# A change to a kernel

A Trainium2 kernel in raw Bass. Each change is traced through the code before it is run; then its result is given, and at the end why.

## The inputs

From the reference program:

~~~python
kernel_name = 'mk_perceiver_d2_seqx_r2_9aad09'
~~~

The reference program's inputs, by name, type and shape:

~~~text
x: float32 [16, 64, 512]
ctx_512: float32 [16, 1601, 256]
L0_xattn_Wq: float32 [512, 512]
L0_xattn_bq: float32 [512]
L0_xattn_Wk: float32 [256, 512]
L0_xattn_bk: float32 [512]
L0_xattn_Wv: float32 [256, 512]
L0_xattn_bv: float32 [512]
L0_xattn_Wo: float32 [512, 512]
L0_xattn_bo: float32 [512]
L0_attn_W_logA: float32 [16, 1, 32]
L0_attn_b_logA: float32 [16, 1]
L0_attn_W_XBC: float32 [16, 160, 32]
L0_attn_b_XBC: float32 [16, 160]
L0_attn_W_gate: float32 [16, 32, 32]
L0_attn_b_gate: float32 [16, 32]
L0_attn_W_out: float32 [512, 512]
L0_attn_b_out: float32 [512]
L0_ffn_router_w: float32 [16, 512]
L0_ffn_router_b: float32 [16]
L0_ffn_w1: float32 [2048, 512]
L0_ffn_b1: float32 [2048]
L0_ffn_w2: float32 [512, 2048]
L0_ffn_b2: float32 [512]
L1_xattn_Wq: float32 [512, 512]
L1_xattn_bq: float32 [512]
L1_xattn_Wk: float32 [256, 512]
L1_xattn_bk: float32 [512]
L1_xattn_Wv: float32 [256, 512]
L1_xattn_bv: float32 [512]
L1_attn_Wq: float32 [512, 64]
L1_attn_Wk: float32 [512, 64]
L1_attn_Wv: float32 [512, 512]
L1_ffn_w_gate: float32 [1536, 512]
L1_ffn_w_up: float32 [1536, 512]
L1_ffn_w_down: float32 [512, 1536]
~~~

## The kernel

This version passes the check below. Parts that the changes do not touch are left out, as marked.

~~~python
from contextlib import ExitStack
import numpy as np
import concourse.bass as bass
from concourse import mybir
F32 = mybir.dt.float32
BF16 = mybir.dt.bfloat16
ALU = mybir.AluOpType
ACT = mybir.ActivationFunctionType
AX = mybir.AxisListType.X
P = 128
B, L, D = 16, 64, 512
TOK = B * L
NT = TOK // P
KD = D // P
NK, CD = 1601, 256
KC = CD // P
H, DH = 16, D // 16
NPAIR = H // 2
KTILES = [(n, min(P, NK - n)) for n in range(0, NK, P)]
CHUNKS = [(n, min(512, NK - n)) for n in range(0, NK, 512)]
NTG = 4
TGROUPS = [KTILES[4 * j:4 * j + 4] for j in range(NTG)]
QW = 401
QUARTERS = [(0, QW)] + [(QW + (QW - 1) * c, QW - 1) for c in range(3)]
NKP = 4 * QW
PTILES = [(n, min(P, NKP - n)) for n in range(0, NKP, P)]
PGROUPS = [PTILES[4 * j:4 * j + 4] for j in range(NTG)]
NROW = 4
ROWS = P // NROW
WKW = (2 * NROW - 1) * ROWS
def turned(c):
    return c * NROW // 4
EPS = 1e-5
ROUND = 12582912.0
BARRED = 1e38
FAR = -3.0e38
QMAX = 32767.0
class Kit:
    def __init__(self, nc, d, out):
        self.nc, self.d, self.out = nc, d, out
        self.used = []
        self.stats = None
        self.x = None
        self.picks = nc.dram_tensor("head_picks", (P, H * P), BF16, kind="Internal").ap()
        self.w1 = nc.dram_tensor("ffn_w1_parts", (4, P, 2, KD, 512), BF16, kind="Internal").ap()
        self.w2 = nc.dram_tensor("ffn_w2_parts", (P, 2, NB, D), BF16, kind="Internal").ap()
        self.queries = nc.dram_tensor("q_rows", (B, P // 4, 4 * 2 * KD * L), BF16, kind="Internal").ap()
        self.scratch = {n: nc.dram_tensor(f"parts_{n}", (P, 2, WCOLS), BF16, kind="Internal").ap()
                        for n in Dequant.MATRICES}
    def sb(self, ctx, name, shape, dt=F32):
        return ctx.enter_context(self.nc.sbuf_tensor(name, shape, dt))
    def ps(self, ctx, name, shape, dt=F32):
        return ctx.enter_context(self.nc.psum_tensor(name, shape, dt))
    def sem(self, ctx, name):
        self.used.append(self.nc.alloc_semaphore(name=name))
        return self.used[-1]
    def tile_stats(self, dve, x, t, done):
        dve.wait_ge(*done)
        if isinstance(t, int):
            dve.bn_stats(self.stats[:, t, :], x[:, t, :])
        else:
            dve.bn_stats(self.stats[:, bass.ds(t, 1), :].rearrange("p a n -> p (a n)"),
                         x[:, bass.ds(t, 1), :].rearrange("p a n -> p (a n)"))
    def clear_semaphores(self):
        self.nc.clear_and_free_semaphores(self.used)
        self.used = []
        self.nc.all_engine_barrier()
class Norm:
    def __init__(self, k, ctx, name, x, ident, banks, xT, loaded=None, xhat=None, split=None):
# ... lines 70 to 74 left out
        self.rstd = k.sb(ctx, name + "_rstd", [P, NT, 1])
        self.xhat = k.sb(ctx, name + "_xhat", [P, NT, D]) if xhat is None else xhat
        self.s_stats = k.sem(ctx, name + "_stats_done")
        self.small = k.sb(ctx, name + "_small", [P, 4, NT])
# ... lines 79 to 85 left out
        before = NT if self.loaded else 0
# ... lines 87 to 110 left out
    def on_tensor(self, pe):
        for t in range(NT):
            self.turn_on_tensor(pe, t)
    def turn_on_tensor(self, pe, t):
        pe.wait_ge(self.s_hat, t + 1)
        if t >= len(self.banks):
            pe.wait_ge(self.s_xT, t - len(self.banks) + 1)
        for j in range(KD):
            last = pe.transpose(self.banks[t % len(self.banks)][:, j * P:(j + 1) * P],
                                self.xhat[:, t, j * P:(j + 1) * P], self.ident[:])
        last.then_inc(self.s_turned, 1)
    def on_scalar(self, nc, act):
        self.root_on_scalar(nc, act)
        for t in range(NT):
            self.turned_on_scalar(nc, act, t)
    def root_on_scalar(self, nc, act):
        act.wait_ge(self.s_var, 1)
        nc.scalar.activation(self.small[:, 1, :], self.small[:, 0, :], ACT.Sqrt).then_inc(self.s_root, 1)
    def turned_on_scalar(self, nc, act, t):
        act.wait_ge(self.s_turned, t + 1)
        for dst in (self.xT,) if self.split is None else (self.xT, self.split[0]):
            last = nc.scalar.copy(dst[:, :, t * P:(t + 1) * P],
                                  self.banks[t % len(self.banks)][:].rearrange("p (j n) -> p j n", j=KD))
        last.then_inc(self.s_xT, 1)
    def low_on_vector(self, dve):
        for t in range(NT):
            c = slice(t * P, (t + 1) * P)
            dve.wait_ge(self.s_xT, t + 1)
            dve.tensor_tensor(self.split[1][:, :, c], self.xT[:, :, c], self.split[0][:, :, c],
                              ALU.subtract).then_inc(self.s_low, 1)
# ... lines 141 to 165 left out
def cross0_queries(k, ident, qT, wk, wv, bk):
    nc, d = k.nc, k.d
    with ExitStack() as ctx:
# ... lines 169 to 194 left out
        def _(sp):
            sp.dma_start(x[:, 0:NT // 2, :], xv[:, 0:NT // 2, :]).then_inc(s_x, 16)
            sp.dma_start(x[:, NT // 2:NT, :], xv[:, NT // 2:NT, :]).then_inc(s_x2, 16)
            sp.dma_start(wq[:], d["L0_xattn_Wq"].rearrange("(j p) n -> p j n", p=P)).then_inc(s_w, 16)
            sp.dma_start(bq[:], d["L0_xattn_bq"]).then_inc(s_w, 16)
            sp.dma_start(wkf[:], d["L0_xattn_Wk"].rearrange("(j p) n -> p j n", p=P)).then_inc(s_wkv, 16)
            sp.dma_start(wvf[:], d["L0_xattn_Wv"].rearrange("(j p) n -> p j n", p=P)).then_inc(s_wkv, 16)
            sp.dma_start(bk[:], d["L0_xattn_bk"]).then_inc(s_wkv, 16)
            sp.wait_ge(s_pick, 4)
            sp.dma_start(k.picks, picks[:].rearrange("p h n -> p (h n)")).then_inc(s_kept, 16)
            sp.wait_ge(s_wkv, 48)
            sp.wait_ge(s_kept, 16)
        @block.gpsimd
        def _(pool):
            pool.memset(picks[:], 0.0).then_inc(s_pick, 1)
            for n in range(3):
                pool.wait_ge(s_pick, n + 1)
                pool.affine_select(out=picks[:], in_=picks[:], compare_op=ALU.not_equal, fill=1.0, base=-32 * n,
                                   pattern=[[-1, H], [0, P]], channel_multiplier=1).then_inc(s_pick, 1)
        @block.vector
        def _(dve):
            norm.on_vector(dve)
# ... lines 217 to 233 left out
        def _(act):
            norm.on_scalar(nc, act)
        @block.tensor
        def _(pe):
            norm.on_tensor(pe)
            pe.wait_ge(s_w, 32)
            pe.wait_ge(norm.s_xT, NT)
            for n, (m, c) in enumerate(groups):
                if n >= 2:
                    pe.wait_ge(s_qf, n - 1)
                for j in range(KD):
                    last = pe.matmul(banks[2 + n % 2][:], wq[:, j, m * P:(m + 1) * P],
                                     xT[:, j, 512 * c:512 * c + 512], start=(j == 0), stop=(j == KD - 1))
                last.then_inc(s_q, 1)
PROJ = []
# ... lines 249 to 253 left out
NPROJ = len(PROJ)
CUTS = [0, 4, 8, 11, 15, 18, 22, 25, NPROJ]
SLICES = list(zip(CUTS[:-1], CUTS[1:]))
RING = 3
EXP_AFTER = 1
NINV = 16
NPT = len(PTILES)
NKT = NPT * P
LAST_KEYS = max(n for n in range(NPROJ) if PROJ[n][0] == "K")
LAST_USE = [max(n for n in range(NPROJ) if (PROJ[n][1] == c if PROJ[n][0] == "K" else P * PROJ[n][2] < QW * (c + 1)))
            for c in range(4)]
def batch_plan(b):
    slots = []
    for p in range(NPAIR if b < B else 3):
        steps = [("proj", n) for n in range(*SLICES[p])] if b < B - 1 else []
        if 2 <= NPAIR * b + p < NPAIR * B + 2:
            steps.append(("pv", NPAIR * b + p - 2))
        if b and p == 2:
            steps.append(("out", b - 1))
        slots.append(steps)
    return slots
PLANS = [batch_plan(b) for b in range(B + 1)]
RING_BASE = [NPROJ]
for _plan in PLANS:
    RING_BASE.append(RING_BASE[-1] + sum(1 for s in _plan for e in s if e[0] != "pv"))
def ring_events(b, p):
    g = RING_BASE[b] + sum(1 for s in PLANS[b][:p] for e in s if e[0] != "pv")
    groups = 0
    for e in PLANS[b][p]:
        if e[0] == "pv":
            yield e, None, False
        else:
            yield e, g, groups == EXP_AFTER and b < B
            g += 1
            groups += 1
def ring_number(b, n):
    return n if b == 0 else next(g for p in range(NPAIR) for e, g, _ in ring_events(b - 1, p) if e == ("proj", n))
def cross0_batches(k, ident, qT, wk, wv, bk, catT, bvT, wo):
    nc, d = k.nc, k.d
    with ExitStack() as ctx:
# ... lines 294 to 305 left out
        rinv = k.sb(ctx, "x0_rowinv", [P, NINV])
        sums = spare[:, 2 * NKT:2 * NKT + NPAIR * L].rearrange("p (a q) -> p a q", a=NPAIR)
        shares = spare[:, 2 * NKT + NPAIR * L:2 * NKT + NPAIR * L + 4 * L]
        fold = k.sb(ctx, "x0_fold", [P, 2, DH])
        zero = k.sb(ctx, "x0_zero", [P, KC])
# ... lines 311 to 323 left out
        hi_done = k.sem(ctx, "x0_hi_done")
        ring_free = k.sem(ctx, "x0_ring_free")
# ... lines 326 to 339 left out
        PAIRS = NPAIR * B
        @block.sync
        def _(sp):
            def load_chunk(b, c, ready):
                if b >= B:
                    return
                if ready is not None:
                    sp.wait_ge(clo_done, ready)
                n0, n = QUARTERS[c]
                sp.dma_start(stage[:, c % 2, :, 0:n], ctxT[:, b, :, n0:n0 + n]).then_inc(ctx_in[c % 2], 16)
            def load_queries(b, free):
                if b >= B:
                    return
                if free is not None:
                    sp.wait_ge(s_done, free)
                for r in range(4):
                    sp.dma_start(qp[32 * r:32 * r + 32, b % 2].rearrange("p a h m q -> p (a h m q)"),
                                 k.queries[b]).then_inc(qp_in[b % 2], 16)
# ... lines 358 to 372 left out
            for b in range(B):
                for p in range(NPAIR):
                    g = NPAIR * b + p
                    u = g % 2
                    sp.wait_ge(ph_done, g + 1)
# ... lines 378 to 382 left out
                    if p == 1:
                        load_chunk(b + 2, 0, 4 * b + 7)
                    if p == 2 and b:
                        load_queries(b + 1, NPAIR * b)
                    if p == 3:
                        load_chunk(b + 2, 1, 4 * b + 8)
# ... lines 389 to 394 left out
        def _(pool):
# ... lines 396 to 399 left out
            def high_part(b, c, ready):
                n = QUARTERS[c][1]
                pool.wait_ge(ctx_in[c % 2], 16 * (2 * b + (c // 2 + 1)))
                pool.wait_ge(ring_full, ready)
                pool.tensor_tensor(chi[:, :, QW * c:QW * c + n], stage[:, c % 2, :, 0:n],
                                   zero[:].unsqueeze(2).broadcast_to([P, KC, n]), ALU.add).then_inc(chi_done, 1)
            def low_part(b, c):
                n = QUARTERS[c][1]
                at = slice(QW * c, QW * c + n)
                pool.wait_ge(chi_done, 4 * b + c + 1)
                pool.tensor_tensor(clo[:, :, at], stage[:, c % 2, :, 0:n], chi[:, :, at],
                                   ALU.subtract).then_inc(clo_done, 1)
# ... lines 412 to 422 left out
            for b in range(B):
                for p in range(NPAIR):
                    g = NPAIR * b + p
                    for part, ahead, c in splits.get(p, ()):
                        if b + ahead < B:
# ... lines 428 to 437 left out
        def _(pe):
            def wait_bank(g):
                if g >= RING:
                    pe.wait_ge(ring_free, g - RING + 1)
# ... lines 442 to 458 left out
            def scores_of(b, p):
# ... lines 460 to 465 left out
                if b or p:
                    pe.wait_ge(exp_done, NPAIR * b + p)
                for i, (hq, hk) in enumerate(((0, 0), (1, 0), (0, 1))):
                    for c, (n0, w) in enumerate(QUARTERS):
# ... lines 470 to 477 left out
            def products(g):
                pp, u, vpar = g % NPAIR, g % 2, g // NPAIR % 2
                if pp == 0:
                    pe.wait_ge(ring_free, RING_BASE[g // NPAIR])
                if g:
                    pe.wait_ge(sum_done, g)
# ... lines 484 to 491 left out
            def folded(b, g):
                if b == 0:
                    pe.wait_ge(fold_set, 1)
                pe.wait_ge(sum_done, NPAIR * (b + 1))
                wait_bank(g)
                pe.wait_ge(inv_done, NPAIR * (b + 1))
                for r in range(2):
                    pe.matmul(ring[g % RING][L * r:L * r + L, 0:4 * L], fold[:].rearrange("p h d -> p (h d)"),
                              sums[:, r::2, :], start=True, stop=True)
                for n in range(4):
                    for r in range(2):
                        for h in range(2):
                            pair = (NPAIR * b + 2 * n + r) % NINV
                            rows = slice(L * r + DH * h, L * r + DH * h + DH)
                            last = pe.matmul(ring[g % RING][rows, 4 * L + L * n:4 * L + L * n + L],
                                             rinv[:, pair:pair + 1].broadcast_to([P, DH]), ident[:, L * h:L * h + L],
                                             start=True, stop=True)
                last.then_inc(ring_full, 1)
            for n in range(NPROJ):
                project(n, 0, n)
            for b, plan in enumerate(PLANS):
                for p in range(len(plan)):
                    if b < B:
                        scores_of(b, p)
                    for e, g, _ in ring_events(b, p):
                        if e[0] == "proj":
                            project(e[1], b + 1, g)
                        elif e[0] == "pv":
                            products(e[1])
                        else:
                            folded(e[1], g)
        @block.scalar
        def _(act):
            def project_hi(n, par, g):
                kind, c, m = PROJ[n]
                act.wait_ge(ring_full, g + 1)
                if kind == "K":
                    n0, w = QW * c, QUARTERS[c][1]
                    nc.scalar.activation(kT[:, par, 0, m, n0:n0 + w], ring[g % RING][:, 0:w], ACT.Identity,
                                         bias=bk[:, KD * turned(c) + m:KD * turned(c) + m + 1]).then_inc(hi_done, 1)
                else:
                    kw = PTILES[m][1]
                    nc.scalar.copy(v[0:kw, par, m, :, 0, :],
                                   ring[g % RING][0:kw, :].rearrange("p (h d) -> p h d", h=H)).then_inc(hi_done, 1)
            def exps(g):
                act.wait_ge(max_done, g + 1)
                if g >= 2:
                    act.wait_ge(pl_done, g - 1)
                nc.scalar.activation(prob[:, g % 2, :].rearrange("p (c n) -> p c n", n=QW), scores, ACT.Exp,
                                     bias=nmax[:, g % 2:g % 2 + 1],
                                     accum_out=rsum[:, g % NINV:g % NINV + 1]).then_inc(exp_done, 1)
            def biased(b, g):
                act.wait_ge(ring_free, g + 1)
                for n in range(4):
                    tile = catT[:, n, L * b:L * b + L]
                    nc.scalar.activation(tile, tile, ACT.Identity, bias=bvT[:, n:n + 1])
            shifted = []
            def high(g):
                act.wait_ge(exp_done, g + 1)
                if g >= 2:
                    act.wait_ge(th_in[g % 2], 16 * (g // 2))
                elif g == 0:
                    act.wait_ge(set_ph, 4)
                nc.scalar.copy(ph[:, g % 2, 0, 0:NKP], prob[:, g % 2, :]).then_inc(ph_done, 1)
            for n in range(NPROJ):
                project_hi(n, 0, n)
            for b, plan in enumerate(PLANS):
                for p in range(len(plan)):
                    pair = NPAIR * b + p
                    while shifted:
                        biased(*shifted.pop())
                    todo = [exps, high] if b < B else []
                    seen = 0
                    for e, g, vector in ring_events(b, p):
                        if g is None:
                            continue
                        if seen == EXP_AFTER and todo:
                            todo.pop(0)(pair)
                        elif seen == EXP_AFTER + 2 and todo:
                            todo.pop(0)(pair)
                        seen += 1
                        if e[0] == "out":
                            act.wait_ge(hi_done, g)
                            act.wait_ge(ring_full, g + 1)
                            nc.scalar.copy(shares, ring[g % RING][:, 4 * L:8 * L]).then_inc(hi_done, 1)
                            shifted.append((e[1], g))
                            continue
                        if vector:
                            continue
                        act.wait_ge(hi_done, g)
                        project_hi(e[1], 1 - b % 2, g)
                    for do in todo:
                        do(pair)
            biased(*shifted.pop())
        @block.vector
        def _(dve):
            def split_chunk(b, c):
                n = QUARTERS[c][1]
                dve.wait_ge(ctx_in[c % 2], 16 * (2 * b + (c // 2 + 1)))
                dve.tensor_copy(chi[:, :, QW * c:QW * c + n], stage[:, c % 2, :, 0:n]).then_inc(chi_done, 1)
            def project_hi(n, par, g):
                kind, c, m = PROJ[n]
                dve.wait_ge(ring_full, g + 1)
                if kind == "K":
                    n0, w = QW * c, QUARTERS[c][1]
                    dve.tensor_scalar(kT[:, par, 0, m, n0:n0 + w], ring[g % RING][:, 0:w],
                                      bk[:, KD * turned(c) + m:KD * turned(c) + m + 1], None, ALU.add).then_inc(hi_done, 1)
                else:
                    kw = PTILES[m][1]
                    dve.tensor_copy(v[0:kw, par, m, :, 0, :],
                                    ring[g % RING][0:kw, :].rearrange("p (h d) -> p h d", h=H)).then_inc(hi_done, 1)
            def project_lo(n, par, g):
                kind, c, m = PROJ[n]
                dve.wait_ge(hi_done, g + 1)
                if kind == "K":
                    n0, w = QW * c, QUARTERS[c][1]
                    dve.scalar_tensor_tensor(
                        kT[:, par, 1, m, n0:n0 + w], ring[g % RING][:, 0:w],
                        bk[:, KD * turned(c) + m:KD * turned(c) + m + 1],
                        kT[:, par, 0, m, n0:n0 + w], ALU.add, ALU.subtract).then_inc(ring_free, 1)
                else:
                    kw = PTILES[m][1]
                    dve.tensor_tensor(v[0:kw, par, m, :, 1, :],
                                      ring[g % RING][0:kw, :].rearrange("p (h d) -> p h d", h=H),
                                      v[0:kw, par, m, :, 0, :], ALU.subtract).then_inc(ring_free, 1)
            def inverse(g):
                dve.wait_ge(exp_done, g + 1)
                dve.reciprocal(rinv[:, g % NINV:g % NINV + 1], rsum[:, g % NINV:g % NINV + 1]).then_inc(inv_done, 1)
            def summed(g):
                dve.wait_ge(pv_done, g + 1)
                dve.tensor_reduce(sums[:, g % NPAIR, :], pv[:, 0:2 * L].rearrange("p (s q) -> p q s", s=2), AX,
                                  ALU.add).then_inc(sum_done, 1)
            half = ident[:].rearrange("p (h s d) -> p h s d", h=2, s=2)
            dve.tensor_tensor(fold[:], half[:, :, 0, :], half[:, :, 1, :], ALU.add).then_inc(fold_set, 1)
            for c in range(1, 4):
                dve.memset(score[:, 512 * c + QW - 1:512 * c + QW], FAR).then_inc(set_pad, 1)
            dve.wait_ge(set_pad, 3)
            dve.wait_ge(set_done, 3)
            split_chunk(0, 0)
            split_chunk(0, 1)
            for n in range(NPROJ):
                if n in (4, 11):
                    split_chunk(0, 2 if n == 4 else 3)
                project_lo(n, 0, n)
            for b, plan in enumerate(PLANS):
                for p in range(len(plan)):
                    pair = NPAIR * b + p
                    if b < B:
                        dve.wait_ge(s_done, pair + 1)
                        dve.tensor_reduce(nmax[:, pair % 2:pair % 2 + 1], scores, mybir.AxisListType.XY, ALU.max,
                                          negate=True).then_inc(max_done, 1)
                    if 3 <= pair:
                        summed(pair - 3)
                    for e, g, vector in ring_events(b, p):
                        if e[0] == "proj":
                            if vector:
                                project_hi(e[1], 1 - b % 2, g)
                            project_lo(e[1], 1 - b % 2, g)
                        elif e[0] == "out":
                            dve.wait_ge(hi_done, g + 1)
                            dve.tensor_tensor(catT[:, :, L * e[1]:L * e[1] + L],
                                              ring[g % RING][:, 0:4 * L].rearrange("p (n q) -> p n q", n=4),
                                              shares.rearrange("p (n q) -> p n q", n=4), ALU.mult).then_inc(ring_free, 1)
                    if b < B:
                        inverse(pair)
def load_x_again(k, sp, x, s_in):
    sp.dma_start(x[:], k.d["x"].rearrange("(t p) n -> p t n", p=P)).then_inc(s_in, 16)
def cross0_output(k, x, catT, wo):
    nc, d = k.nc, k.d
    NB_O = 8
    with ExitStack() as ctx:
        bo = k.sb(ctx, "o0_bo", [P, D])
        banks = [k.ps(ctx, f"o0_bank{n}", [P, 512]) for n in range(8)]
        s_in = k.sem(ctx, "o0_in")
        s_x = k.sem(ctx, "o0_x")
        s_sum = k.sem(ctx, "o0_sum")
        s_out = k.sem(ctx, "o0_out")
        block = ctx.enter_context(nc.Block())
        @block.sync
        def _(sp):
            load_x_again(k, sp, x, s_in)
            sp.dma_start(bo[:], d["L0_xattn_bo"].partition_broadcast(P)).then_inc(s_in, 16)
            sp.wait_ge(s_in, 32)
        @block.tensor
        def _(pe):
            for t in range(NT):
                if t >= NB_O:
                    pe.wait_ge(s_out, t - NB_O + 1)
                for i in range(4):
                    last = pe.matmul(banks[t % NB_O][:], catT[:, i, t * P:(t + 1) * P], wo[:, i, :],
                                     start=(i == 0), stop=(i == 3))
                last.then_inc(s_sum, 1)
        @block.vector
        def _(dve):
            dve.wait_ge(s_in, 32)
            for t in range(NT):
                dve.tensor_tensor(x[:, t, :], x[:, t, :], bo[:], ALU.add).then_inc(s_x, 1)
            for t in range(NT):
                dve.wait_ge(s_x, t + 1)
                dve.wait_ge(s_sum, t + 1)
                dve.tensor_tensor(x[:, t, :], x[:, t, :], banks[t % NB_O][:], ALU.add).then_inc(s_out, 1)
                k.tile_stats(dve, x, t, (s_out, t + 1))
NS = 64
XA = P + 4
SETS = (6, 0, 2)
def state_space(k, ident, tri, x):
    nc, d = k.nc, k.d
    with ExitStack() as ctx:
        xT = k.sb(ctx, "m_xT", [P, KD, TOK])
        wB = k.sb(ctx, "m_wB", [P, KD, NS])
        wC = k.sb(ctx, "m_wC", [P, KD, NS])
        wXA = k.sb(ctx, "m_wXA", [P, KD, XA])
        wG = k.sb(ctx, "m_wG", [P, KD, P])
        wO = k.sb(ctx, "m_wO", [P, KD, D])
        bB = k.sb(ctx, "m_bB", [P, 2, NPAIR])
        bC = k.sb(ctx, "m_bC", [P, 2, NPAIR])
        bG = k.sb(ctx, "m_bG", [P, KD])
        bX = k.sb(ctx, "m_bX", [P, D])
        bA = k.sb(ctx, "m_bA", [P, H])
        bO = k.sb(ctx, "m_bO", [P, D])
        part_rows = slice(0, 64 + H)
        sel3 = k.sb(ctx, "m_sel3", [P, H, P], BF16)
        bT = k.sb(ctx, "m_bT", [P, NPAIR, TOK])
        cT = k.sb(ctx, "m_cT", [P, NPAIR, TOK])
        xn = k.sb(ctx, "m_xn", [P, NT, D])
        xb = k.sb(ctx, "m_xb", [P, 2, D])
        gT = k.sb(ctx, "m_gT", [P, KD, TOK])
        la3 = k.sb(ctx, "m_la", [P, NT, 64 + H])
        la = k.sb(ctx, "m_la_sum", [P, NT, H])
        cum3 = k.sb(ctx, "m_cum3", [P, TOK], BF16)
        minus3 = k.sb(ctx, "m_minus3", [P, TOK], BF16)
        ident_b = k.sb(ctx, "m_ident_b", [P, P], BF16)
        barred = k.sb(ctx, "m_barred", [P, 4, P], BF16)
        rest = k.sb(ctx, "m_cum_rest", [P, TOK])
        middle = k.sb(ctx, "m_cum_middle", [P, TOK], BF16)
        decay = k.sb(ctx, "m_decay", [P, 2, 2, 4, P])
        dec = decay[:, 1]
        mix = k.sb(ctx, "m_mix", [P, 2, 4, P])
        two = [k.ps(ctx, f"m_banks{n}", [P, 1024]) for n in range(4)]
        banks = [two[n // 2][:, 512 * (n % 2):512 * (n % 2) + 512] for n in range(8)]
        spare = xT[:].rearrange("p j n -> p (j n)")
        fw = spare[:, 0:2048].rearrange("p (u n) -> p u n", u=2)
        fw_parts = spare[:, 2048:4096].bitcast(BF16).rearrange("p (u h n) -> p u h n", u=2, h=2)
        zero = k.sb(ctx, "m_zero_col", [P, 1])
        s_fw = [k.sem(ctx, f"m_fw_in{n}") for n in range(2)]
        s_fhi = k.sem(ctx, "m_fw_high")
        s_flo = k.sem(ctx, "m_fw_low")
        s_fout = [k.sem(ctx, f"m_fw_out{n}") for n in range(2)]
        s_zero = k.sem(ctx, "m_zero")
        s_sel3 = k.sem(ctx, "m_sel3_in")
        s_w = k.sem(ctx, "m_w_in")
        s_b = k.sem(ctx, "m_b_in")
        s_p = k.sem(ctx, "m_p_full")
        s_pf = k.sem(ctx, "m_p_free")
        s_x = k.sem(ctx, "m_x_full")
        s_xb = k.sem(ctx, "m_xb_done")
        s_xn = k.sem(ctx, "m_xn_done")
        s_g = k.sem(ctx, "m_g_full")
        s_gT = k.sem(ctx, "m_gT_done")
        s_la = k.sem(ctx, "m_la_done")
        s_la3 = k.sem(ctx, "m_la3_done")
        s_c = k.sem(ctx, "m_cum_full")
        s_bar = k.sem(ctx, "m_bar_done")
        s_cumT = k.sem(ctx, "m_cumT_done")
        s_r = k.sem(ctx, "m_r_full")
        s_dec = k.sem(ctx, "m_dec_done")
        s_mix = k.sem(ctx, "m_mix_done")
        s_y = k.sem(ctx, "m_y_full")
        s_yg = k.sem(ctx, "m_yg_done")
        s_o = k.sem(ctx, "m_o_full")
        s_xo = k.sem(ctx, "m_xo")
        s_out = k.sem(ctx, "m_out")
        norm = Norm(k, ctx, "m", x, ident, banks[0:2], xT)
        yg = norm.xhat[:].rearrange("p t n -> p (t n)").rearrange("p (g n) -> p g n", g=KD)
        block = ctx.enter_context(nc.Block())
        steps = [(w, g, c) for w in range(2) for g in range(KD) for c in range(2)]
        units = [(t, g) for t in range(NT) for g in range(KD)]
        GATE_FROM = len(steps) - 2 * KD
        def projected(t):
            return two[1 + t % 2][:].rearrange("p (b n) -> p b n", b=2)[:, :, 0:2 * XA].rearrange(
                "p b (g n) -> p b g n", g=2)
        @block.gpsimd
        def _(pool):
            pool.memset(la3[:], 0.0).then_inc(s_zero, 1)
            pool.memset(zero[:], 0.0).then_inc(s_zero, 1)
            pool.wait_ge(s_zero, 2)
            pool.wait_ge(s_xo, NT)
            for i in range(16):
# ... lines 780 to 803 left out
            def load_part(i):
                if i >= 2:
                    sp.wait_ge(s_flo, i - 1)
                if i < 8:
                    src = d["L0_ffn_w1"].rearrange("(j p) n -> p j n", p=P)[:, i // 2, 1024 * (i % 2):1024 * (i % 2) + 1024]
                    sp.dma_start(fw[:, i % 2], src).then_inc(s_fw[i % 2], 16)
                else:
                    src = d["L0_ffn_w2"].rearrange("(j p) n -> p j n", p=P)[:, 2 * (i - 8):2 * (i - 8) + 2, :]
                    sp.dma_start(fw[:, i % 2].rearrange("p (j n) -> p j n", j=2), src).then_inc(s_fw[i % 2], 16)
# ... lines 813 to 830 left out
            def inputs(t):
                pe.wait_ge(norm.s_xT, t + 1)
                if t >= 2:
                    pe.wait_ge(s_xb, t - 1)
                    pe.wait_ge(s_la, t - 1)
                for g in range(KD):
                    last = pe.matmul(banks[2 + 2 * (t % 2) + g // 2][:, XA * (g % 2):XA * (g % 2) + XA],
                                     xT[:, g, t * P:(t + 1) * P], wXA[:, g, :], start=True, stop=True)
                last.then_inc(s_x, 1)
# ... lines 840 to 846 left out
            def gate(n):
                if n >= 2:
                    pe.wait_ge(s_gT, n - 1)
                pe.matmul(banks[4 + n % 2], wG[:, n // 2, :], xT[:, n // 2, 512 * (n % 2):512 * (n % 2) + 512],
                          start=True, stop=True).then_inc(s_g, 1)
# ... lines 852 to 878 left out
            def products(n):
                t, g = units[n]
                pe.wait_ge(s_mix, n + 1)
                if n == 0:
                    pe.wait_ge(s_xn, NT)
                if n >= 2:
                    pe.wait_ge(s_yg, n - 1)
                for a in range(4):
                    last = pe.matmul(banks[6 + n % 2][32 * a:32 * a + 32, 0:P],
                                     xn[:, t, P * g + 32 * a:P * g + 32 * a + 32], mix[:, n % 2, a, :],
                                     start=True, stop=True)
                last.then_inc(s_y, 1)
# ... lines 891 to 921 left out
        def _(act):
            def inputs(t):
                act.wait_ge(s_xb, t + 1)
                nc.scalar.activation(xn[:, t, :], xb[:, t % 2, :], ACT.Silu).then_inc(s_xn, 1)
# ... lines 926 to 938 left out
            for n in range(len(units)):
# ... lines 940 to 942 left out
                nc.scalar.activation(dec[:, n % 2], banks[n % 2][:].rearrange("p (a i) -> p a i", a=4), ACT.Exp,
                                     scale=-1.0).then_inc(s_dec, 1)
        @block.vector
        def _(dve):
            norm.on_vector(dve)
# ... lines 948 to 984 left out
            def gated(n):
                t, g = units[n]
                dve.wait_ge(s_y, n + 1)
                dve.tensor_tensor(yg[:, g, t * P:(t + 1) * P], banks[6 + n % 2][:, 0:P],
                                  gT[:, g, t * P:(t + 1) * P], ALU.mult).then_inc(s_yg, 1)
            def mixed(n):
                dve.wait_ge(s_dec, n + 1)
                dve.wait_ge(s_r, 2 * (n + 1))
                if n >= 2:
                    dve.wait_ge(s_y, n - 1)
                for r in range(2):
                    last = dve.tensor_tensor(mix[:, n % 2, r::2, :], dec[:, n % 2, r::2, :],
                                             banks[2 + 2 * (n % 2) + r][:, 0:2 * P].rearrange("p (a i) -> p a i", a=2),
                                             ALU.mult)
                last.then_inc(s_mix, 1)
# ... lines 1000 to 1010 left out
TERMS = ((0, 0), (1, 0), (0, 1))
NB, BW = 16, 128
TOPK = NB // 4
def block_ffn(k, ident, x):
    nc, d = k.nc, k.d
    with ExitStack() as ctx:
# ... lines 1017 to 1065 left out
        SECOND = 10
        @block.sync
        def _(sp):
            sp.dma_start(rw[:], d["L0_ffn_router_w"].rearrange("(j p) n -> p j n", p=P)).then_inc(s_in, 16)
            sp.dma_start(rb[:], d["L0_ffn_router_b"].partition_broadcast(P)).then_inc(s_in, 16)
            sp.dma_start(b1[:], d["L0_ffn_b1"]).then_inc(s_in, 16)
            sp.dma_start(b2[:], d["L0_ffn_b2"].partition_broadcast(P)).then_inc(s_in, 16)
            sp.dma_start(sel[:].rearrange("p h n -> p (h n)"), k.picks[0:NB]).then_inc(s_in, 16)
            for q in range(4):
                sp.dma_start(w1[:, q].rearrange("p h j n -> p (h j n)"),
                             k.w1[q].rearrange("p h j n -> p (h j n)")).then_inc(w1_in[q], 16)
            sp.dma_start(w2[:].rearrange("p h j n -> p (h j n)"), k.w2.rearrange("p h j n -> p (h j n)")).then_inc(w2_in, 16)
            dq.on_sync(sp)
            sp.wait_ge(s_in, 80)
# ... lines 1080 to 1094 left out
        def _(pe):
            def routed(t):
                pe.wait_ge(norm.s_xT, t + 1)
                for j in range(KD):
                    last = pe.matmul(banks[2 + 4 * (t // 4)][:, NB * (t % 4):NB * (t % 4) + NB], xT[:, j, t * P:(t + 1) * P], rw[:, j, :],
                                     start=(j == 0), stop=(j == KD - 1))
                if t % 4 == 3:
                    last.then_inc(s_r, 1)
# ... lines 1103 to 1109 left out
            def hidden(n):
                blk, c = groups[n]
                if c == 0 and blk % 4 == 0:
                    pe.wait_ge(w1_in[blk // 4], 16)
                if blk == 0:
# ... lines 1115 to 1117 left out
                for i, (hw, hx) in enumerate(TERMS):
                    for j in range(KD):
                        last = pe.matmul(banks[3 + n % 3][:], w1[:, blk // 4, hw, j, blk % 4 * BW:blk % 4 * BW + BW],
                                         xs[:, hx, j, 512 * c:512 * c + 512],
                                         start=(i == 0 and j == 0), stop=(i == 2 and j == KD - 1))
                last.then_inc(s_h, 1)
            def masks(n):
                blk, c = groups[n]
                if n >= 2:
                    pe.wait_ge(s_masked, n - 1)
                pe.matmul(banks[6 + n % 2][:], sel[:, blk, :], maskT[:, 512 * c:512 * c + 512],
                          start=True, stop=True).then_inc(s_mt, 1)
            def turned_masks(c):
                pe.wait_ge(s_v[c], 12)
                for t in range(4):
                    last = pe.transpose(banks[c][0:NB, P * t:P * t + P], mask[:, 4 * c + t, :], ident[:])
                last.then_inc(s_mtt, 1)
# ... lines 1135 to 1153 left out
            for t in range(NT):
                if t >= 2:
                    pe.wait_ge(s_out, t - 1)
                for i, (hh, hw) in enumerate(TERMS):
                    for j in range(NB):
                        last = pe.matmul(banks[t % 2][:], h[:, hh, j, t * P:(t + 1) * P], w2[:, hw, j, :],
                                         start=(i == 0 and j == 0), stop=(i == 2 and j == NB - 1))
                    if i == 2:
                        last.then_inc(s_y, 1)
# ... lines 1163 to 1165 left out
        def _(act):
            def high(n):
                blk, c = groups[n]
                act.wait_ge(s_masked, n + 1)
                nc.scalar.copy(h[:, 0, blk, 512 * c:512 * c + 512], masked[:, n % 2, :]).then_inc(s_hhi, 1)
# ... lines 1171 to 1186 left out
            for i in range(dq.count):
                if dq.turn_at(i) >= len(groups) - 1:
                    dq.high_on_scalar(act, i)
        @block.vector
        def _(dve):
            norm.on_vector(dve)
# ... lines 1193 to 1196 left out
            def tiles(c):
                return slice(4 * c, 4 * c + 4)
            def wide(a):
                return a.unsqueeze(2).broadcast_to([P, 4, NB])
# ... lines 1201 to 1215 left out
            def compared(c):
                p = prob[:, tiles(c), :]
                dve.wait_ge(s_v[c], 6)
                dve.tensor_tensor(beats[:, 0], p.unsqueeze(2).broadcast_to([P, 4, NB, NB]),
                                  p.unsqueeze(3).broadcast_to([P, 4, NB, NB]), ALU.is_ge).then_inc(s_v[c], 1)
            def below(c):
                dve.wait_ge(s_v[c], 7)
                dve.tensor_tensor(beats[:, 1], beats[:, 0], lower[:].unsqueeze(1).broadcast_to([P, 4, NB, NB]),
                                  ALU.mult).then_inc(s_v[c], 1)
            def beaten(c):
                dve.wait_ge(s_v[c], 8)
                dve.tensor_reduce(rank[:, 0, tiles(c), :], beats[:, 1], AX, ALU.add).then_inc(s_v[c], 1)
            def beating(c):
                dve.wait_ge(s_v[c], 8)
                dve.tensor_reduce(rank[:, 1, tiles(c), :], beats[:, 1].rearrange("p t i j -> p t j i"), AX,
                                  ALU.add).then_inc(s_v[c], 1)
            def masked_of(c):
                dve.wait_ge(s_v[c], 10)
                dve.tensor_tensor(rank[:, 2, tiles(c), :], rank[:, 0, tiles(c), :], rank[:, 1, tiles(c), :],
                                  ALU.subtract).then_inc(s_v[c], 1)
                dve.wait_ge(s_v[c], 11)
                dve.wait_ge(s_order, 1)
                dve.scalar_tensor_tensor(mask[:, tiles(c), :], rank[:, 2, tiles(c), :], float(NB - 1 - TOPK),
                                         order[:].broadcast_to([P, 4, NB]), ALU.add, ALU.is_lt).then_inc(s_v[c], 1)
            def turned_mask(c):
                dve.wait_ge(s_mtt, c + 1)
                dve.tensor_copy(maskT[:, 512 * c:512 * c + 512], banks[c][0:NB, :]).then_inc(s_mtc, 1)
# ... lines 1243 to 1250 left out
            for n, (blk, c) in enumerate(groups):
# ... lines 1252 to 1267 left out
                elif n == SECOND:
                    turned_mask(1)
                elif n >= NB and n - NB < NT:
                    dve.tensor_tensor(x[:, n - NB, :], x[:, n - NB, :], b2[:], ALU.add).then_inc(s_xo, 1)
                for i in dq.turns(n - 1):
# ... lines 1273 to 1287 left out
def cross1(k, ident, x):
    nc, d = k.nc, k.d
    with ExitStack() as ctx:
        qk = k.sb(ctx, "y_qk", [P, NT, KC, P])
        cq = k.sb(ctx, "y_cq", [1, TOK])
        cT = k.sb(ctx, "y_ctxT", [P, 2, 2, KC, NK])
        cn = k.sb(ctx, "y_ctx", [P, 2, 2, len(KTILES), CD])
        cT_in = [k.sem(ctx, f"y_ctxT_in{n}") for n in range(2)]
        cn_in = [k.sem(ctx, f"y_ctx_in{n}") for n in range(2)]
        cross1_queries(k, ident, x, qk, cq, cT, cT_in, cn, cn_in)
        cross1_batches(k, ident, x, qk, cq, cT, cT_in, cn, cn_in)
def cross1_queries(k, ident, x, qk, cq, cT, cT_in, cn, cn_in):
    nc, d = k.nc, k.d
    with ExitStack() as ctx:
# ... lines 1302 to 1362 left out
        def _(act):
            norm.on_scalar(nc, act)
        @block.vector
        def _(dve):
            norm.on_vector(dve)
# ... lines 1368 to 1381 left out
def cross1_batches(k, ident, x, qk, cq, cT, cT_in, cn, cn_in):
    nc, d = k.nc, k.d
    with ExitStack() as ctx:
# ... lines 1385 to 1414 left out
        def _(sp):
            def load(u, par, ready):
                one = isinstance(u, int)
                if ready is not None:
                    sp.wait_ge(s_s, ready)
                if not one:
                    sp.dma_start(qs[:, par], qk[:, bass.ds(u, 1)].rearrange("p a j q -> p (a j) q")).then_inc(qs_in[par], 16)
                for s in () if one else range(2):
                    src = ctxT[:, bass.ds(2 * u + s, 1)].rearrange("p a j n -> p (a j) n")
                    sp.dma_start(cT[:, par, s], src).then_inc(cT_in[par], 16)
                if ready is not None:
                    sp.wait_ge(s_pv, ready)
                sp.dma_start(cqs[:, par:par + 1],
# ... lines 1428 to 1438 left out
        def each_tile(eng, do):
            do(0, 0, True, False)
            do(1, 1, True, True)
            with eng.Fori(0, (NT - 2) // 2) as i:
                for a in range(2):
                    do(2 * i + 2 + a, a, True, True)
            do(NT, NT % 2, False, True)
        @block.tensor
        def _(pe):
            def tile(u, par, scores, products):
                if scores:
                    n_in = 32 * (u // 2 + 1) if isinstance(u, int) else 16 * (u + (1 if par else 2))
                    n_q = None if isinstance(u, int) else 8 * (u - (1 if par else 0))
                    queries = qk[:, u] if isinstance(u, int) else qs[:, par]
                    if not isinstance(u, int):
                        pe.wait_ge(qs_in[par], n_q)
                    pe.wait_ge(cT_in[par], n_in)
# ... lines 1456 to 1464 left out
                if products:
# ... lines 1466 to 1470 left out
                    def turn(j):
                        t = (other + j) % 2
                        if j >= 2 or not (isinstance(u, int) and u == 1):
                            pe.wait_ge(s_tf, 5 * (u - 1) + j - 1)
                        for i, (k0, kw) in enumerate(TGROUPS[j]):
                            last = pe.transpose(tb[t][0:kw, P * i:P * i + P], prob[:, other, k0:k0 + kw], ident[:])
                        last.then_inc(s_t, 1)
                    def product(j):
                        pe.wait_ge(s_tf, 5 * (u - 1) + j + 1)
                        for i, (k0, kw) in enumerate(TGROUPS[j]):
                            for s in range(2):
                                last = pe.matmul(pv[L * s:L * s + L, 0:CD], pT[0:kw, j, P * i + L * s:P * i + L * s + L],
                                                 cn[0:kw, other, s, 4 * j + i, :],
                                                 start=(j == 0 and i == 0), stop=(j == NTG - 1))
                        return last
                    turn(0)
                    turn(1)
                    if not (isinstance(u, int) and u == 1):
                        pe.wait_ge(s_o, u - 1)
                    product(0)
# ... lines 1491 to 1500 left out
                    pe.wait_ge(s_tf, 5 * u)
                    if not (isinstance(u, int) and u == 1):
                        pe.wait_ge(s_x, u - 1)
                    for j in range(KC):
# ... lines 1505 to 1508 left out
        def _(act):
            def tile(u, par, scores, products):
                other = 1 - par
                def turned_back(j):
                    t = (other + j) % 2
                    n, kw = P * len(TGROUPS[j]), TGROUPS[j][0][1]
                    act.wait_ge(s_t, 5 * (u - 1) + j + 1)
                    nc.scalar.copy(pT[0:kw, j, 0:n], tb[t][0:kw, 0:n]).then_inc(s_tf, 1)
# ... lines 1517 to 1528 left out
            each_tile(act, tile)
        @block.vector
        def _(dve):
            def tile(u, par, scores, products):
# ... lines 1533 to 1558 left out
DQ = 64
def self1(k, ident, low, x, wug, wd, w_in):
    nc, d = k.nc, k.d
    with ExitStack() as ctx:
# ... lines 1563 to 1590 left out
        def _(sp):
            for n, w in enumerate(("L1_attn_Wq", "L1_attn_Wk")):
                sp.dma_start(wq[:, n], d[w].rearrange("(j p) n -> p j n", p=P)).then_inc(s_in, 16)
            sp.dma_start(wv[:], d["L1_attn_Wv"].rearrange("(j p) n -> p j n", p=P)).then_inc(s_in, 16)
            for n in (1, 0):
                sp.dma_start(wug[:, n], k.scratch[Dequant.MATRICES[n]]).then_inc(w_in[n], 16)
            sp.dma_start(wd[:].rearrange("p h m n -> p h (m n)"), k.scratch[Dequant.MATRICES[2]]).then_inc(w_in[2], 16)
            sp.wait_ge(s_in, 48)
# ... lines 1599 to 1608 left out
            def values(t):
                if t >= 2:
                    pe.wait_ge(s_vc, t - 1)
                for j in range(KD):
                    last = pe.matmul(banks[t % 2][:], xT[:, j, t * P:(t + 1) * P], wv[:, j, :],
                                     start=(j == 0), stop=(j == KD - 1))
                last.then_inc(s_v, 1)
# ... lines 1616 to 1638 left out
        def _(act):
            norm.on_scalar(nc, act)
            for t in range(NT):
                act.wait_ge(s_v, t + 1)
                nc.scalar.copy(v[:, t, :], banks[t % 2][:]).then_inc(s_vc, 1)
            act.wait_ge(s_b, 1)
            for t in range(NT):
                nc.scalar.activation(prob[:, t, :], sc[:, t, :], ACT.Exp, bias=stat[:, 1, t:t + 1],
                                     scale=float(DQ) ** -0.5, accum_out=stat[:, 2, t:t + 1]).then_inc(s_e, 1)
        @block.vector
        def _(dve):
            norm.on_vector(dve)
# ... lines 1651 to 1673 left out
NF = 1536
MF = NF // P
QB = 32
WCOLS = NF * D // P
class Dequant:
    MATRICES = ("L1_ffn_w_up", "L1_ffn_w_gate", "L1_ffn_w_down")
    SLOTS, PARTS = 4, 3
    EARLY = 13
    FIRST = 6
    def __init__(self, k, ctx, stage, bank, ident):
        self.k, self.nc, self.bank, self.ident = k, k.nc, bank, ident
# ... lines 1685 to 1695 left out
        for n, name in enumerate(self.MATRICES):
            src = k.d[name].rearrange("(o p) c -> p o c", p=P)
            for a in range(MF):
                j, og = (a // (MF // 4), a % (MF // 4)) if n < 2 else (a, 0)
                c0 = (j * NF if n < 2 else 512 * j) + 512 * og
                self.pieces.append((src[:, 4 * og:4 * og + 4, P * j:P * j + P], k.scratch[name][:, :, c0:c0 + 512]))
        self.count = len(self.pieces)
    def front_at(self, i):
        return self.FIRST + 2 * i if i < self.EARLY else 32 + i - self.EARLY
    def turn_at(self, i):
        return min(self.front_at(i) + 4, 33) if i < self.EARLY else self.front_at(i) + 1
    def fronts(self, slot):
        return [i for i in range(self.count) if self.front_at(i) == slot]
    def turns(self, slot):
        return [i for i in range(self.count) if self.turn_at(i) == slot]
    def on_sync(self, sp):
        def load(i):
            if i >= self.SLOTS:
                sp.wait_ge(self.s_turn, i - self.SLOTS + 1)
            sp.dma_start(self.w[:, i % self.SLOTS, :].rearrange("p (o c) -> p o c", o=4),
                         self.pieces[i][0]).then_inc(self.s_in[i % self.SLOTS], 16)
# ... lines 1717 to 1744 left out
    def multiply_on_gpsimd(self, pool, i):
        blocks = self.w[:, i % self.SLOTS, :].rearrange("p (b n) -> p b n", n=QB)
        pool.wait_ge(self.s_unit, 6 * i + 6)
        pool.tensor_tensor(blocks, blocks, self.scale[:, i % self.SLOTS, 0].unsqueeze(2).broadcast_to([P, 512 // QB, QB]),
                           ALU.mult).then_inc(self.s_back, 1)
    def turn_on_tensor(self, pe, i):
        pe.wait_ge(self.s_back, i + 1)
        if i:
            pe.wait_ge(self.s_lo, i)
        for a in range(4):
            last = pe.transpose(self.bank[:, P * a:P * a + P], self.w[:, i % self.SLOTS, P * a:P * a + P], self.ident[:])
        last.then_inc(self.s_turn, 1)
    def high_on_scalar(self, act, i):
        act.wait_ge(self.s_turn, i + 1)
        if i >= self.PARTS:
            act.wait_ge(self.s_out[i % self.PARTS], 16 * (i // self.PARTS))
        self.nc.scalar.copy(self.parts[:, i % self.PARTS, 0, :], self.bank[:]).then_inc(self.s_hi, 1)
    def low_on_vector(self, dve, i):
        dve.wait_ge(self.s_hi, i + 1)
        dve.tensor_tensor(self.parts[:, i % self.PARTS, 1, :], self.bank[:], self.parts[:, i % self.PARTS, 0, :],
                          ALU.subtract).then_inc(self.s_lo, 1)
def quant_ffn(k, ident, x, wug, wd, s_w):
    nc, d = k.nc, k.d
    with ExitStack() as ctx:
# ... lines 1769 to 1775 left out
        NB_T = 4
# ... lines 1777 to 1820 left out
        NB_G = 6
        STEPS = [range((MF + 4) * m // MF, (MF + 4) * (m + 1) // MF) for m in range(MF)]
        @block.sync
        def _(sp):
            out = k.out.rearrange("(t p) n -> p t n", p=P)
            for t in range(NT):
                sp.wait_ge(s_x, t + 1)
                sp.dma_start(out[:, t, :], x[:, t, :]).then_inc(s_st, 16)
            sp.wait_ge(s_st, 16 * NT)
# ... lines 1830 to 1833 left out
            def spread(n):
                pool.wait_ge(s_peak, n + 1)
                pool.partition_all_reduce(peak[:, n, 1:2], peak[:, n, 0:1], P,
                                          bass.bass_isa.ReduceOp.max).then_inc(s_all, 1)
# ... lines 1838 to 1850 left out
        def _(pe):
            norm.on_tensor(pe)
            for n, (w, m, c) in enumerate(groups):
# ... lines 1854 to 1860 left out
                for i, (hw, hx) in enumerate(TERMS):
                    for j in range(KD):
                        last = pe.matmul(banks[2 + n % NB_G][:], wt[:, hw, j, m * P:(m + 1) * P],
                                         xs[:, hx, j, 512 * c:512 * c + 512],
                                         start=(i == 0 and j == 0), stop=(i == 2 and j == KD - 1))
                last.then_inc(s_ug, 1)
            pe.wait_ge(s_am, len(groups))
            pe.wait_ge(s_w[2], 16)
            for m in range(MF):
                pe.wait_ge(s_ol, m + 1)
                for t in range(NT):
                    for i, (hh, hw) in enumerate(TERMS):
                        last = pe.matmul(banks[t][:], osplit[:, hh, m, t * P:(t + 1) * P], wd[:, hw, m, :],
                                         start=(m == 0 and i == 0), stop=(m == MF - 1 and i == 2))
                    if m == MF - 1:
                        last.then_inc(s_y, 1)
        @block.scalar
        def _(act):
# ... lines 1879 to 1886 left out
            def hidden(n):
                w, m, c = groups[n]
                act.wait_ge(s_ug, n + 1)
                nc.scalar.mul((up, gate)[w][:, m, 512 * c:512 * c + 512], banks[2 + n % NB_G][:],
                              unit[:, 0, 0:1]).then_inc(s_ugc, 1)
            def rounded(dst, src, n, done):
                nc.scalar.activation(dst, src, ACT.Identity, bias=big[:], scale=unit[:, n, 1:2]).then_inc(done, 1)
# ... lines 1894 to 1930 left out
            for m in range(MF):
                rounded(gate[:, m, :], gate[:, m, :], 4, s_o1)
        @block.vector
        def _(dve):
            def peak_of(n, a):
                dve.tensor_reduce(peak[:, n, 0:1], a, AX, ALU.max).then_inc(s_peak, 1)
            def unit_of(n, count, factor):
                dve.wait_ge(s_all, n + 1)
                dve.tensor_scalar(unit[:, n, 0:1], peak[:, n, 1:2], factor / QMAX, 1e-12, ALU.mult, ALU.max).then_inc(s_unit, 1)
                dve.wait_ge(s_unit, count)
                dve.reciprocal(unit[:, n, 1:2], unit[:, n, 0:1]).then_inc(s_unit, 1)
# ... lines 1942 to 1954 left out
            def absmax(n):
                w, m, c = groups[n]
                dve.wait_ge(s_ugc, n + 1)
                dve.tensor_reduce(amax[:, 2 - w, 2 * m + c:2 * m + c + 1], (up, gate)[w][:, m, 512 * c:512 * c + 512],
                                  AX, ALU.max, apply_absolute_value=True).then_inc(s_am, 1)
# ... lines 1960 to 2071 left out
def load_small(k, pairs):
    nc = k.nc
    with ExitStack() as ctx:
        s = k.sem(ctx, "small_in")
        block = ctx.enter_context(nc.Block())
        @block.sync
        def _(sp):
            for dst, src in pairs:
                sp.dma_start(dst[:], src).then_inc(s, 16)
            sp.wait_ge(s, 16 * len(pairs))
def columns(a):
    return np.ascontiguousarray(a.reshape(-1, P).T)
def by_head(w):
    return w.transpose(2, 0, 1).reshape(DH, KD, 4, w.shape[1]).transpose(2, 0, 1, 3)
def diagonal(w, width):
    out = np.zeros((P, KD, width), np.float32)
    for a in range(4):
        out[DH * a:DH * a + DH, :, DH * a:DH * a + DH] = w[a]
    return out
def beside(out, w):
    for a in range(4):
        out[DH * a:DH * a + DH, :, P + a:P + a + 1] = w[a]
    return out
def both_halves(a):
    return np.ascontiguousarray(np.concatenate([a, np.roll(a, P // 2, axis=0)], axis=1))
# ... lines 2097 to 2131 left out
def kernel(**inputs):
    import concourse.bacc as _bacc
    from concourse.bass_utils import run_bass_kernel_spmd as _run
    nc = _bacc.Bacc("TRN2", target_bir_lowering=False, num_devices=1)
    arrays = lay_out({n: np.asarray(a) for n, a in inputs.items()})
    d = {n: nc.dram_tensor(f"in_{n}", a.shape, mybir.dt.from_np(a.dtype), kind="ExternalInput").ap()
         for n, a in arrays.items()}
    out = nc.dram_tensor("out", (TOK, D), F32, kind="ExternalOutput").ap()
    build(nc, d, out)
    r = _run(nc, [{f"in_{n}": a for n, a in arrays.items()}], core_ids=[0])
    return r.results[0]["out"].reshape(B, L, D)
~~~

## The check

Each version is built for the chip and then run in the instruction-level simulator with its race detector on. The run must end, and the outputs must be finite and agree with the reference within bounds. A version can fail by a data race, a semaphore race, a deadlock, NaN or inf, wrong values, a read of memory that it has not written, or a refusal by the build. The simulator fills memory that was never written with NaN and refuses most reads of bytes that still belong to an earlier tile.

## Change 1, to the kernel above

~~~diff
--- before.py
+++ after.py
@@ -629,6 +629,7 @@
             dve.wait_ge(set_done, 3)
             split_chunk(0, 0)
             split_chunk(0, 1)
+            held = []
             for n in range(NPROJ):
                 if n in (4, 11):
                     split_chunk(0, 2 if n == 4 else 3)
@@ -640,13 +641,19 @@
                         dve.wait_ge(s_done, pair + 1)
                         dve.tensor_reduce(nmax[:, pair % 2:pair % 2 + 1], scores, mybir.AxisListType.XY, ALU.max,
                                           negate=True).then_inc(max_done, 1)
+                    while held:
+                        project_lo(*held.pop())
                     if 3 <= pair:
                         summed(pair - 3)
-                    for e, g, vector in ring_events(b, p):
+                    events = list(ring_events(b, p))
+                    for e, g, vector in events:
                         if e[0] == "proj":
                             if vector:
                                 project_hi(e[1], 1 - b % 2, g)
-                            project_lo(e[1], 1 - b % 2, g)
+                            if (e, g, vector) == events[-2] and p < NPAIR - 1:
+                                held.append((e[1], 1 - b % 2, g))
+                            else:
+                                project_lo(e[1], 1 - b % 2, g)
                         elif e[0] == "out":
                             dve.wait_ge(hi_done, g + 1)
                             dve.tensor_tensor(catT[:, :, L * e[1]:L * e[1] + L],
~~~

### Trace

1. The diff, hunk by hunk.
 - Hunk 1 adds the Python list `held`, built before the vector prologue. It touches no memory.
 - Hunk 2a, at the top of each slot, pops `held` after the max reduce and runs `project_lo`. That reads `ring[g % RING]` in PSUM and the high half in `kT` or `v`, writes the low half, waits on `hi_done` and increments `ring_free`.
 - Hunk 2b turns the events into a list. A projection equal to `events[-2]` in slots p < 7 goes into `held`; the others run at once.

2. Which event is `events[-2]`? `batch_plan` puts projections first, then `pv` if `2 <= NPAIR * b + p < NPAIR * B + 2`, then `out` if `b and p == 2`.
 - b = 3, p = 4: `SLICES[4] = (15, 18)` gives proj 15, 16, 17, pv. The held one is proj 17, the last projection.
 - b = 3, p = 2: three projections, pv, out. `events[-2]` is pv, so nothing is held.
 - b = 0, p = 0: `SLICES[0] = (0, 4)` and pair 0 is below 2, so there is no pv. The list is proj 0, 1, 2, 3 and the held one is proj 2, with proj 3 behind it. At b = 0, p = 1 the list is proj 4 to 7, and proj 6 is held.
 - b = 15: no projections. b = 16: p = 0 has a single event, but the index is evaluated only for a projection, so no IndexError arises.

3. The ordinary held case, b = 3, p = 4. Its `ring_free` increment comes after all smaller g, and before slot 5's projections. Could it block? The pop follows `s_done` of pair 29. On TensorE, `scores_of(3, 5)` has the printed wait `exp_done >= 29`, which the previous slot's exp meets without `ring_free`. The intervening pv has only the printed waits `sum_done` and, at pp == 0, `ring_free >= RING_BASE[g // NPAIR]`. That pv runs in slot 2 of a batch, after slot 1's pop position, and p = 7 holds nothing, so the base count is reached. Part of `scores_of` and `products` is left out. The printed waits close no cycle.

4. The early case, b = 0, p = 0. Let N = NPROJ. `RING_BASE[0]` is N, so projections 0 to 3 carry g = N to N+3. The prologue leaves `ring_free` at N.
 - g = N: `project_lo`, count N+1.
 - g = N+1: this is the vector group (`groups == EXP_AFTER`); high then low, count N+2.
 - g = N+2: held, with no increment.
 - g = N+3: `project_lo` waits `hi_done >= N+4`, reads bank (N+3) % 3, and the count becomes N+3.
 ScalarE still supplies the high of N+2 and N+3 in turn, so this does not stall. The bank of N+2 has not had its low read.

5. What does the count N+3 permit? `wait_bank(g)` is `pe.wait_ge(ring_free, g - RING + 1)`.
 - g = N+4: needs N+2, bank (N+1) % 3, rightly free.
 - g = N+5: needs N+3, bank (N+2) % 3. The low of N+3 met that count, yet the bank is still owed to the held `project_lo(2, 1, N+2)`.
 - g = N+6: needs N+4, which comes only with the held increment.
 So the wrong bank is open to g = N+5 alone in this slot.

6. Does anything else order the held read before the matmuls of N+5? In slot 1 VectorE does `dve.wait_ge(s_done, 2)`, the max reduce over the scores, and then the held low. TensorE in slot 1 does `scores_of(0, 1)`, projection N+4, projection N+5. The scores precede both. TensorE's own queue then carries on, while VectorE must first go through a reduce of 4 × 401 elements at one per cycle at 0.96 GHz, about 1.7 µs. Even without timing, the max and the low have no edge to N+5: `max_done` goes to ScalarE's `exps(1)`, whose `exp_done` is awaited by the next `scores_of`, not by projection N+5. Part of `project` is left out; the printed release of a ring bank is `ring_free`, and VectorE's next increment of it is the held low itself, after the read.

7. Consequence. The matmuls of N+5 write ring bank (N+2) % 3 while or before VectorE reads it for the low half of projection 2. The Trainium skill's PSUM page says a TensorE write and a VectorE access of one bank and quadrant at once is a collision that the hardware does not arbitrate. If the write lands first, the low half would be the new projection less the old high half: finite but wrong.

8. Slot b = 0, p = 1 repeats it: g = N+6 held, N+7 freed first, and N+9 needs `ring_free >= N+7`, met by the low of N+7. From pair 2 on a pv is last and the order is right again.

9. Remaining places. `project_lo` at the pop uses stored par and g, so late evaluation of `b` is harmless. The high half it subtracts is guarded by `hi_done >= g + 1`. All `ring_free` increments come from VectorE in queue order, so the count itself is not ambiguous; it merely names the wrong bank. No operand or size changes.

10. Weighing. No cycle and no illegal operand appears. The fault met first is the unordered PSUM access at g = N+5 in batch 0, present on every schedule since no edge exists; wrong values would come after it. The forecast is a data race.

Verdict before the run: it fails with a data race (chance of passing: 4 in 100).

### Result

The version failed with a data race.

~~~text
PsumBankConflict: PSUM bank conflict (core 0): PE WRITE(x0_ring1) and the earlier DVE READ(x0_ring1) both use PSUM bank 5, partitions 0-31, and nothing orders them: the earlier instruction is DVE instruction #103 and engine PE is only synchronized with DVE instructions through #100.
Prior Instruction I-14501 : DVE TensorScalarPtr wait:S[x0_hi_done]>=32 out=[dt.bfloat16@x0_kT_set+22456:[[25664, 128], [1, 401]]] in=[dt.float32@x0_ring1_set:[[512, 128], [1, 401]], dt.float32@bk_set+2:[[16, 128], [1, 1]], dt.bfloat16@x0_kT_set+16040:[[25664, 128], [1, 401]]] op0=AluOpType.add reverse0=False op1=AluOpType.subtract reverse1=False apply_transpose=False is_tensor_scalar_addr=False is_scalar_tensor_tensor=True is_tensor_tensor_scan=False negate_second_output=False  update:S[x0_ring_free]++1
Current Instruction I-2203 :  PE Matmult wait:S[x0_ring_free]>=32 out=[dt.float32@x0_ring1_set:[[512, 128], [1, 400]]] in=[dt.bfloat16@x0_ctx_hi_set+401:[[3208, 128], [1, 400]], dt.bfloat16@wk_split_set+320:[[3584, 128], [1, 128]]] start_tensor_calc=True stop_tensor_calc=False tile_size=(128, 128) tile_position=(0, 0) 
~~~

## Trying a fix

Steps 4 and 5 found this fault. With `NPROJ` = 29, the read waiting on `x0_hi_done` >= 32 is held g = 31; the PE write waiting on `x0_ring_free` >= 32 is g = 34, also in `x0_ring1`. A repair must hold a low only behind pv, so `ring_free` stays in g order, in slots 0 and 1 alike.

~~~diff
--- before.py
+++ after.py
@@ -651,5 +651,5 @@
                             if vector:
                                 project_hi(e[1], 1 - b % 2, g)
-                            if (e, g, vector) == events[-2] and p < NPAIR - 1:
+                            if (e, g, vector) == events[-2] and events[-1][0] == "pv" and p < NPAIR - 1:
                                 held.append((e[1], 1 - b % 2, g))
                             else:
~~~

Pairs 0 and 1 now hold nothing, and no low runs behind a later group's, so each `ring_free` count again names the right bank. A held wait needs only `s_done` of the next pair, which printed lines reach without the held increment. The remaining risk is a left-out wait in `scores_of` or `products` that could deadlock, or an ordering that relied on the low preceding `max_done`; neither looks likely. Chance of passing: 91 in 100.

The patched version passed the check.

The pass confirms that, with no slot of any batch holding a low, no race or deadlock remains in the simulator; the patched version was not run on a chip. The patch cures the fault but gives up every hold: `events[-1][0]` is the event `("pv", n)`, never the string `"pv"`, so `held.append` is not reached in any slot. "must hold a low only behind pv" is too strict: the low of a slot's last ring group may be held. "needs only `s_done`" omits `dve.wait_ge(hi_done, g + 1)`.

## Why change 1 failed

`pe.wait_ge(ring_free, g - RING + 1)` takes the count to mean that every group up to g - 3 has been read, so the low parts must run in g order. Before the change each slot's loop ran them so.

A chip could be harmed: by the Trainium skill's PSUM page such an overlap in one bank and quadrant raises `PSUM_COLLISION`. A matmul that lands first spoils the low part; not run.

The trace in hindsight. The forecast was right, and step 5 decided it. Steps 2 to 4 recount correctly, and step 8's repeat holds: group 38 needs 36, met by the low of 36 while 35 is held. One clause of step 8 is false: from pair 2 on a pv is not always last, since slot 2 of every plan from 1 on ends with out. In plans 1 to 15 `events[-2]` there is the pv, as step 2 says for b = 3, and in plan 16 the out stands alone; nothing is held in either case, so the order is right all the same. Steps 3 and 6 leaned on `project`, `scores_of` and `products`, which are partly left out. The result settles the doubt in step 6: TensorE was synchronized with VectorE only through #100 and the held read is #103. Step 8's second occurrence was not reached by the failing run; the patched version, which removes both, passed.

To carry over. When a change defers a read whose increment frees a slot of a ring counted by one semaphore, list each slot's events, including the first slots that lack the usual trailing event, and check that no later group's increment overtakes the deferred one.
